# Exchange of the first rounding copies of W and V between the scalar and vector engines at kernel start

A Trainium2 kernel in raw Bass, reviewed for correctness before it was run.

## The reference

~~~python
import numpy as np
import jax
import jax.numpy as jnp
def _softmax(x, axis=-1):
    return jax.nn.softmax(x, axis=axis)
def _gelu(x):
    return jax.nn.gelu(x, approximate=True)
def _silu(x):
    return jax.nn.silu(x)
def _sigmoid(x):
    return jax.nn.sigmoid(x)
def _layernorm(x, axis=-1, eps=1e-05):
    m = jnp.mean(x, axis=axis, keepdims=True)
    v = jnp.var(x, axis=axis, keepdims=True)
    return (x - m) / jnp.sqrt(v + eps)
def _scatter_add(tgt, idx, src, axis=0):
    return tgt.at[idx].add(src)
def _segment_sum(src, seg, n):
    return jax.ops.segment_sum(src, seg, n)
kernel_name = 'mk_adaln_ffn_d1_seqx_r4_ea4fd5'
def setup_inputs(seed: int=0):
    np.random.seed(seed)
    _w = jnp.asarray
    def _rec_inputs():
        import jax
        import jax.numpy as jnp
        _rk = jax.random.key(seed)
        x = -0.000125 + 0.9999 * jax.random.normal(jax.random.fold_in(_rk, 1), (32, 64, 1024), jnp.float32)
        _lenS = 64 - jax.random.randint(jax.random.fold_in(_rk, 7), (32,), 0, max(1, 64 // 4) + 1, jnp.int32)
        _lenS2 = 64 - jax.random.randint(jax.random.fold_in(_rk, 8), (32,), 0, max(1, 64 // 4) + 1, jnp.int32)
        itok_B_0_7 = jax.random.randint(jax.random.fold_in(_rk, 11), (32,), 0, 8, jnp.int32)
        return (x, itok_B_0_7)
    x, itok_B_0_7 = _rec_inputs()
    def _L0_cond_setup():
        import jax, jax.numpy as jnp
        import numpy as np
        TOP_K = 2
        LANG_BIAS = 5.0
        SCALING = 32.0 / 16.0
        LANGUAGE_PAD_ID = -1
        key = jax.random.key(seed)
        ks = jax.random.split(key, 6)
        B, T, D, O, E, R = (4, 512, 1024, 1024, 8, 16)
        x = jax.random.normal(ks[0], (B, T, D), dtype=jnp.float32)
        language_ids = jax.random.randint(ks[1], (B,), 0, E).astype(jnp.int64)
        W = jax.random.normal(ks[2], (O, D), dtype=jnp.float32) * (1.0 / np.sqrt(D))
        Wr = jax.random.normal(ks[3], (E, D), dtype=jnp.float32) * (1.0 / np.sqrt(D))
        A = jax.random.normal(ks[4], (E, R, D), dtype=jnp.float32) * (1.0 / np.sqrt(D))
        Bm = jax.random.normal(ks[5], (O, R), dtype=jnp.float32) * 0.0
        Bm = jnp.broadcast_to(Bm, (E, O, R)) + jax.random.normal(ks[5], (E, O, R), dtype=jnp.float32) * 0.02
        return {'x': x, 'language_ids': language_ids, 'W': W, 'Wr': Wr, 'A': A, 'B': Bm}
    _L0_cond_all = _L0_cond_setup()
    _L0_cond_in = {k: v for k, v in _L0_cond_all.items() if k in ('W', 'Wr', 'A', 'B')}
    del _L0_cond_all
    def _L0_ffn_setup():
        import jax, jax.numpy as jnp
        import numpy as np
        OUT, IN, RANK = (1024, 1024, 256)
        B, T = (4, 1024)
        key = jax.random.key(seed)
        kx, ku, ks, kv = jax.random.split(key, 4)
        x = jax.random.normal(kx, (B, T, IN), dtype=jnp.float32)
        U = jax.random.normal(ku, (OUT, RANK), dtype=jnp.float32) / np.sqrt(OUT)
        S = jax.random.uniform(ks, (RANK,), dtype=jnp.float32, minval=0.1, maxval=10.0)
        S = jnp.sort(S)[::-1]
        V = jax.random.normal(kv, (IN, RANK), dtype=jnp.float32) / np.sqrt(IN)
        return {'x': x, 'U': U, 'S': S, 'V': V}
    _L0_ffn_all = _L0_ffn_setup()
    _L0_ffn_in = {k: v for k, v in _L0_ffn_all.items() if k in ('U', 'S', 'V')}
    del _L0_ffn_all
    return {'x': x, 'itok_B_0_7': itok_B_0_7, 'L0_cond_W': _L0_cond_in['W'], 'L0_cond_Wr': _L0_cond_in['Wr'], 'L0_cond_A': _L0_cond_in['A'], 'L0_cond_B': _L0_cond_in['B'], 'L0_ffn_U': _L0_ffn_in['U'], 'L0_ffn_S': _L0_ffn_in['S'], 'L0_ffn_V': _L0_ffn_in['V']}
def reference(x, itok_B_0_7, L0_cond_W, L0_cond_Wr, L0_cond_A, L0_cond_B, L0_ffn_U, L0_ffn_S, L0_ffn_V):
    import jax
    import jax.numpy as jnp
    def _L0_cond_ref(x, language_ids, W, Wr, A, B):
        import jax, jax.numpy as jnp
        import numpy as np
        TOP_K = 2
        LANG_BIAS = 5.0
        SCALING = 32.0 / 16.0
        LANGUAGE_PAD_ID = -1
        base = jnp.einsum('btd,od->bto', x, W)
        E = Wr.shape[0]
        logits = jnp.einsum('btd,ed->bte', x.astype(jnp.float32), Wr.astype(jnp.float32))
        expert_targets = language_ids
        valid = expert_targets >= 0
        tgt = jnp.where(valid, expert_targets, 0)
        bias = jax.nn.one_hot(tgt, E, dtype=logits.dtype) * LANG_BIAS
        bias = jnp.where(valid[:, None], bias, 0.0)
        logits = logits + bias[:, None, :]
        topw, topi = jax.lax.top_k(logits, TOP_K)
        weights = jax.nn.softmax(topw, axis=-1)
        gates = jnp.sum(jax.nn.one_hot(topi, E, dtype=weights.dtype) * weights[..., None], axis=-2)
        gates = gates.astype(x.dtype)
        h = jnp.einsum('btd,erd->bter', x, A)
        lora_out = jnp.einsum('bter,bte,eor->bto', h, gates, B)
        return base + SCALING * lora_out
    def _L0_ffn_ref(x, U, S, V):
        import jax, jax.numpy as jnp
        import numpy as np
        OUT, IN, RANK = (1024, 1024, 256)
        B, T = (4, 1024)
        weight = U * S[None, :] @ V.T
        return jnp.einsum('bti,oi->bto', x, weight)
    x = x + _L0_ffn_ref(_L0_cond_ref(x, itok_B_0_7, L0_cond_W, L0_cond_Wr, L0_cond_A, L0_cond_B), L0_ffn_U, L0_ffn_S, L0_ffn_V)
    return x
_drawn_inputs = setup_inputs
def setup_inputs(seed=0):
    import zlib
    import numpy as np
    out = dict(_drawn_inputs(seed))
    spreads = {}
    factors = {'L0_cond_Wr': 4.052}
    for name, (base, spread) in spreads.items():
        noise = np.random.default_rng([zlib.crc32(name.encode()), seed]).standard_normal(out[name].shape)
        drawn = base * np.exp(spread * noise) if base else spread * noise
        out[name] = jnp.asarray(drawn.astype(out[name].dtype))
    for name, factor in factors.items():
        out[name] = (out[name] * factor).astype(out[name].dtype)
    return out
~~~

## The kernel before

This version passed the check below.

~~~python
from contextlib import ExitStack
import concourse.bass as bass
from concourse import mybir
F32 = mybir.dt.float32
F32R = mybir.dt.float32r
I32 = mybir.dt.int32
U32 = mybir.dt.uint32
ALU = mybir.AluOpType
ACT = mybir.ActivationFunctionType
LANG_BIAS = 5.0
SCALING = 32.0 / 16.0
def adaln_ffn(nc, xt, x, ids, VW, W, AW, B, U, S, out):
    P = 128
    TILES, _, DC, _ = xt.shape
    D = DC * P
    E = 8
    ER = AW.shape[2] - E
    R = ER // E
    OC, _, HQ = W.shape
    O = OC * P
    RANK = U.shape[1] * P
    MC = RANK // P
    BANK = 512
    HALF = D // BANK
    CPB = BANK // P
    LOG = ER
    Z0 = ER + E
    COLS = ER + E + RANK
    TCOLS = ER + E + P
    MH = HQ // P
    WRING = 4
    XTR = 4
    XR = 6
    GATE_STEPS = 7
    FINS = 4
    assert ER == P and O == D and DC == 2 * MH and RANK * 2 == BANK and COLS <= BANK
    x_v = x.rearrange("(g p) d -> g p d", p=P)
    out_v = out.rearrange("b t d -> (b t) d").rearrange("(g p) d -> g p d", p=P)
    with ExitStack() as ctx:
        def sb(name, shape, dt):
            return ctx.enter_context(nc.sbuf_tensor(name, shape, dt))
        def bank(name):
            return ctx.enter_context(nc.psum_tensor(name, [P, BANK], F32))
        def sem(name):
            return ctx.enter_context(nc.semaphore(name))
        x_all = sb("x_all", [P, XR, D], F32)
        xt_raw = sb("xt_raw", [P, XTR, DC, P], F32)
        xT_hi = sb("xT_hi", [P, XTR, DC, P], F32R)
        xT_lo = sb("xT_lo", [P, XTR, DC, P], F32R)
        vw_raw = sb("vw_raw", [P, OC, RANK + HQ], F32)
        w_raw = sb("w_raw", [P, OC, HQ], F32)
        w_hi = sb("w_hi", [P, WRING, HQ], F32R)
        w_lo = sb("w_lo", [P, WRING, HQ], F32R)
        v_hi = sb("v_hi", [P, OC, RANK], F32R)
        v_lo = sb("v_lo", [P, OC, RANK], F32R)
        aw_raw = sb("aw_raw", [P, DC, ER + E], F32)
        b_hi = sb("b_hi", [P, OC, ER], F32R)
        b_lo = sb("b_lo", [P, OC, ER], F32R)
        proj_hi = sb("proj_hi", [P, DC, COLS], F32R)
        proj_lo = sb("proj_lo", [P, DC, COLS], F32R)
        us_hi = sb("us_hi", [P, MC, O], F32R)
        us_lo = sb("us_lo", [P, MC, O], F32R)
        s_col = sb("s_col", [P, MC], F32)
        bv_hi = sb("bv_hi", [P, RANK], F32R)
        bv_lo = sb("bv_lo", [P, RANK], F32R)
        ident = sb("ident", [P, P], F32)
        ids_i = sb("ids_i", [P, TILES], I32)
        ids_f = sb("ids_f", [P, TILES], F32)
        iota_e = sb("iota_e", [P, E], F32)
        target = sb("target", [P, TILES, E], F32)
        logit = sb("logit", [P, E], F32)
        top = sb("top", [P, 8], F32)
        top_i = sb("top_i", [P, 8], U32)
        dtop = sb("dtop", [P, 2], F32)
        etop = sb("etop", [P, 2], F32)
        esum = sb("esum", [P, 1], F32)
        rsum = sb("rsum", [P, 1], F32)
        chosen = sb("chosen", [P, 2, E], F32)
        pick = sb("pick", [P, 2, E], F32)
        gate = sb("gate", [P, E], F32)
        gh = sb("gh", [P, 2, ER], F32)
        ghT_hi = sb("ghT_hi", [P, 2 * P], F32R)
        ghT_lo = sb("ghT_lo", [P, 2 * P], F32R)
        z_sb = sb("z_sb", [P, 2, P], F32)
        zs = sb("zs", [P, 5, P], F32)
        zh = w_hi[:, :, :].rearrange("p c n -> p (c n)")[:, 0:2 * 7 * P].rearrange("p (q j n) -> p q j n", q=2, j=7)
        zl = w_lo[:, :, :].rearrange("p c n -> p (c n)")[:, 0:2 * 7 * P].rearrange("p (q j n) -> p q j n", q=2, j=7)
        w_flat = w_raw[:, :, :].rearrange("p c n -> p (c n)")
        b_raw = w_flat[:, 0:OC * ER].rearrange("p (c n) -> p c n", c=OC)
        u_raw = w_flat[:, OC * ER:OC * ER + MC * O].rearrange("p (m o) -> p m o", m=MC)
        y = vw_raw[:, :, :].rearrange("p c n -> p (c n)")[:, 0:MC * O].rearrange("p (m o) -> p m o", m=MC)
        tsum = vw_raw[:, :, :].rearrange("p c n -> p (c n)")[:, MC * O:2 * MC * O].rearrange("p (j n) -> p j n", n=BANK)
        ups = vw_raw[:, :, :].rearrange("p c n -> p (c n)")[:, 2 * MC * O:2 * MC * O + 3 * BANK].rearrange(
            "p (j n) -> p j n", n=BANK)
        th = v_hi[:, :, :].rearrange("p c n -> p (c n)").rearrange("p (j n) -> p j n", n=BANK)
        tl = v_lo[:, :, :].rearrange("p c n -> p (c n)").rearrange("p (j n) -> p j n", n=BANK)
        pj = [bank("pj0"), bank("pj1")]
        fin = [bank(f"fin{n}") for n in range(FINS)]
        gt = bank("gt")
        zt = bank("zt")
        gt_both = gt[:, 0:2 * P]
        bv_ps = gt[:, RANK:2 * RANK]
        zt_v = zt[:, :].rearrange("p (m t n) -> p m t n", m=MC, t=2)
        vw_load = [sem(f"vw_load{k}") for k in range(OC)]
        vw_rest_load = sem("vw_rest_load")
        w_load = [sem(f"w_load{k}") for k in range(OC)]
        aw_load = sem("aw_load")
        b_load = sem("b_load")
        u_load = sem("u_load")
        s_load = sem("s_load")
        ids_load = sem("ids_load")
        xt_load = [sem(f"xt_load{j}") for j in range(XTR)]
        x_load = [sem(f"x_load{j}") for j in range(XR)]
        stored = [sem(f"stored{j}") for j in range(XR)]
        act_warm = sem("act_warm")
        const = sem("const")
        setup = sem("setup")
        w_hi_done = sem("w_hi_done")
        w_first_hi = sem("w_first_hi")
        w_lo_done = sem("w_lo_done")
        v_hi_done = sem("v_hi_done")
        v_lo_done = sem("v_lo_done")
        w_used = sem("w_used")
        aw_hi = sem("aw_hi")
        aw_lo = sem("aw_lo")
        b_hi_done = sem("b_hi_done")
        b_lo_done = sem("b_lo_done")
        p_ready = sem("p_ready")
        p_hi = sem("p_hi")
        p_lo = sem("p_lo")
        us_hi_done = sem("us_hi_done")
        us_lo_done = sem("us_lo_done")
        bv_done = sem("bv_done")
        bv_hi_done = sem("bv_hi_done")
        bv_lo_done = sem("bv_lo_done")
        xt_hi = sem("xt_hi")
        xt_lo = sem("xt_lo")
        pj_done = sem("pj_done")
        xt_used = sem("xt_used")
        gate_step = sem("gate_step")
        dtop_ready = sem("dtop_ready")
        exp_done = sem("exp_done")
        gh_done = sem("gh_done")
        gt_done = sem("gt_done")
        gt_hi = sem("gt_hi")
        gt_lo = sem("gt_lo")
        z_copied = sem("z_copied")
        zt_done = sem("zt_done")
        x22_copied = sem("x22_copied")
        sums_done = sem("sums_done")
        za_hi = sem("za_hi")
        za_lo = sem("za_lo")
        zb_hi = sem("zb_hi")
        zb_lo = sem("zb_lo")
        y_done = sem("y_done")
        tsum_done = sem("tsum_done")
        th_done = sem("th_done")
        tl_done = sem("tl_done")
        prod = sem("prod")
        u_copied = sem("u_copied")
        fin_read = sem("fin_read")
        side_add = sem("side_add")
        end_prod = sem("end_prod")
        end_read = sem("end_read")
        LAST = TILES - 1
        PAIRS = TILES // 2
        FAST = PAIRS - 2
        HEAD_PRODS = 2 * HALF
        PRODS = 7
        READS = 6
        ADDS = 3
        bank_a, bank_b, bank_c, bank_d = fin
        def w_chunk(i):
            return vw_raw[:, i // 2, RANK:RANK + HQ] if i % 2 == 0 else w_raw[:, i // 2, :]
        block = ctx.enter_context(nc.Block())
        @block.sync
        def _(sp):
            def load_w(k):
                sp.dma_start(w_raw[:, k, :], W[k, :, :]).then_inc(w_load[k], 16)
            def load_xt(t):
                if t >= XTR:
                    sp.wait_ge(xt_lo, t - XTR + 1)
                sp.dma_start(xt_raw[:, t % XTR, :, :], xt[t, :, :, :]).then_inc(xt_load[t % XTR], 16)
            def load_x(t):
                if t >= XR:
                    sp.wait_ge(stored[t % XR], 16 * (t // XR))
                sp.dma_start(x_all[:, t % XR, :], x_v[t, :, :]).then_inc(x_load[t % XR], 16)
            def store_head(t):
                sp.wait_ge(end_read, HALF * t + HALF)
                sp.dma_start(out_v[t, :, :], x_all[:, t % XR, :]).then_inc(stored[t % XR], 16)
            def store_pair(p):
                sp.wait_ge(fin_read, READS * (p - 1) + 6)
                sp.dma_start(out_v[2 * p, :, :], x_all[:, (2 * p) % XR, :]).then_inc(stored[(2 * p) % XR], 16)
                sp.wait_ge(side_add, ADDS * (p - 1) + 3)
                sp.dma_start(out_v[2 * p + 1, :, :], x_all[:, (2 * p + 1) % XR, :]).then_inc(stored[(2 * p + 1) % XR], 16)
            first = RANK + P
            sp.dma_start(vw_raw[:, 0, 0:first], VW[0, :, 0:first]).then_inc(vw_load[0], 16)
            load_w(0)
            load_w(1)
            for k in range(2, OC):
                sp.dma_start(vw_raw[:, k, :], VW[k, :, :]).then_inc(vw_load[k], 16)
                load_w(k)
                if k == 2:
                    sp.dma_start(ids_i[:, :], ids).then_inc(ids_load, 16)
                if k == 4:
                    sp.dma_start(aw_raw[:, :, :], AW).then_inc(aw_load, 16)
                if k == 5:
                    load_xt(0)
                if k == 6:
                    sp.wait_ge(w_lo_done, 4)
                    sp.dma_start(b_raw, B).then_inc(b_load, 16)
            for t in range(1, XTR):
                load_xt(t)
            sp.dma_start(s_col[:, :], S).then_inc(s_load, 16)
            sp.wait_ge(w_lo_done, 12)
            sp.dma_start(u_raw, U).then_inc(u_load, 16)
            for t in range(XR):
                load_x(t)
            for p in range(PAIRS):
                if 2 * p >= XR:
                    load_x(2 * p)
                    load_x(2 * p + 1)
                if 2 * p + XTR < TILES:
                    load_xt(2 * p + XTR)
                    load_xt(2 * p + 1 + XTR)
                if p == 2:
                    store_head(0)
                    store_head(1)
                if p >= 3:
                    store_pair(p - 2)
            p = PAIRS - 2
            sp.wait_ge(fin_read, READS * (p - 1) + 4)
            sp.dma_start(out_v[2 * p, :, 0:BANK], x_all[:, (2 * p) % XR, 0:BANK]).then_inc(stored[(2 * p) % XR], 16)
            sp.wait_ge(fin_read, READS * (p - 1) + 5)
            sp.wait_ge(side_add, ADDS * (p - 1) + 3)
            sp.dma_start(out_v[2 * p + 1, :, :], x_all[:, (2 * p + 1) % XR, :]).then_inc(stored[(2 * p + 1) % XR], 16)
            sp.wait_ge(fin_read, READS * (p - 1) + 6)
            sp.dma_start(out_v[2 * p, :, BANK:D], x_all[:, (2 * p) % XR, BANK:D]).then_inc(stored[(2 * p) % XR], 16)
            for n in range(5):
                t, lo, hi = ((LAST - 1, 0, BANK), (LAST - 1, BANK, D), (LAST, 0, BANK),
                             (LAST, BANK, BANK + BANK // 2), (LAST, BANK + BANK // 2, D))[n]
                sp.wait_ge(end_read, HEAD_PRODS + n + 1)
                sp.dma_start(out_v[t, :, lo:hi], x_all[:, t % XR, lo:hi]).then_inc(stored[t % XR], 16)
            for j in range(XR):
                n = len(range(j, TILES, XR)) + (2 if j == LAST % XR else 1 if j in ((LAST - 1) % XR, (LAST - 3) % XR) else 0)
                sp.wait_ge(stored[j], 16 * n)
        @block.gpsimd
        def _(pool):
            nc.gpsimd.memset(ident[:, :], 0.0).then_inc(const, 1)
            pool.wait_ge(const, 1)
            nc.gpsimd.affine_select(out=ident[:, :], in_=ident[:, :], compare_op=ALU.not_equal, fill=1.0,
                                    base=0, pattern=[[-1, P]], channel_multiplier=1).then_inc(const, 1)
            for e in range(E):
                nc.gpsimd.memset(iota_e[:, e:e + 1], float(e)).then_inc(const, 1)
            def split_x(t):
                pool.wait_ge(xt_hi, t + 1)
                nc.gpsimd.tensor_sub(xT_lo[:, t % XTR, :, :], xt_raw[:, t % XTR, :, :],
                                     xT_hi[:, t % XTR, :, :].bitcast(F32)).then_inc(xt_lo, 1)
            def make_tsum(j):
                if j == 1:
                    pool.wait_ge(tsum_done, 1)
                if j == 3:
                    pool.wait_ge(tsum_done, 2)
                a, b = ((y[:, 0, BANK:], y[:, 0, 0:BANK]), (y[:, 1, BANK:], tsum[:, 0, :]),
                        (y[:, 1, BANK:], y[:, 0, BANK:]), (y[:, 1, 0:BANK], tsum[:, 1, :]))[j]
                nc.gpsimd.tensor_sub(tsum[:, j, :], a, b).then_inc(tsum_done, 1)
            def side(t, n, j):
                cols = slice(n * BANK, (n + 1) * BANK)
                pool.wait_ge(x_load[t % XR], 16 * (t // XR + 1))
                nc.gpsimd.tensor_add(x_all[:, t % XR, cols], x_all[:, t % XR, cols], ups[:, j, :]).then_inc(side_add, 1)
            split_x(0)
            split_x(1)
            split_x(2)
            pool.wait_ge(us_lo_done, MC)
            split_x(3)
            for j in range(4):
                make_tsum(j)
            for p in range(1, PAIRS):
                if p < PAIRS - 1:
                    pool.wait_ge(gh_done, 2 * p + 2)
                    split_x(2 * p + 2)
                    split_x(2 * p + 3)
                if p >= 2:
                    pool.wait_ge(fin_read, READS * (p - 2) + 1)
                    side(2 * p - 1, 0, 1)
                    side(2 * p - 2, 1, 1)
                    pool.wait_ge(fin_read, READS * (p - 2) + 3)
                    side(2 * p - 1, 1, 2)
        @block.tensor
        def _(pe):
            def triple(dst, l_hi, l_lo, r_hi, r_lo, first, last, shared=False):
                nc.tensor.matmul(dst, l_hi, r_hi, start=first, stop=False, skip_group_check=shared)
                nc.tensor.matmul(dst, l_hi, r_lo, start=False, stop=False, skip_group_check=shared)
                return nc.tensor.matmul(dst, l_lo, r_hi, start=False, stop=last, skip_group_check=shared)
            def p_dst(h, m):
                j = MH * h + m
                return fin[j // 2][:, RANK * (j % 2):RANK * (j % 2 + 1)]
            def p_first():
                last = None
                pe.wait_ge(v_hi_done, 1)
                for m in range(MH):
                    if m == 0:
                        pe.wait_ge(w_first_hi, 1)
                    if m == 1:
                        pe.wait_ge(w_hi_done, 1)
                    cols = slice(m * P, (m + 1) * P)
                    nc.tensor.matmul(p_dst(0, m), w_hi[:, 0, cols], v_hi[:, 0, :], start=False, stop=False,
                                     skip_group_check=True)
                pe.wait_ge(v_lo_done, 1)
                for m in range(MH):
                    cols = slice(m * P, (m + 1) * P)
                    nc.tensor.matmul(p_dst(0, m), w_hi[:, 0, cols], v_lo[:, 0, :], start=False, stop=False,
                                     skip_group_check=True)
                pe.wait_ge(w_lo_done, 1)
                for m in range(MH):
                    cols = slice(m * P, (m + 1) * P)
                    last = nc.tensor.matmul(p_dst(0, m), w_lo[:, 0, cols], v_hi[:, 0, :], start=False, stop=True,
                                            skip_group_check=True)
                last.then_inc(w_used, 1)
            def p_chunk(i):
                k, h = divmod(i, 2)
                pe.wait_ge(w_lo_done, i + 1)
                if h == 0:
                    pe.wait_ge(v_lo_done, k + 1)
                for m in range(MH):
                    cols = slice(m * P, (m + 1) * P)
                    last = triple(p_dst(h, m), w_hi[:, i % WRING, cols], w_lo[:, i % WRING, cols],
                                  v_hi[:, k, :], v_lo[:, k, :], False, True, shared=True)
                    if k == OC - 1 and m % 2 == 1:
                        last.then_inc(p_ready, 1)
                if k < OC - 1:
                    last.then_inc(w_used, 1)
            def project(t):
                q, r = t % 2, t % XTR
                pe.wait_ge(xt_lo, t + 1)
                if t >= 2:
                    pe.wait_ge(gh_done, t - 1)
                    pe.wait_ge(z_copied, t - 1)
                for k in range(DC):
                    if t == 0 and k == 0:
                        pe.wait_ge(aw_lo, 1)
                    if t == 0 and k % 2 == 0:
                        pe.wait_ge(p_lo, k // 2 + 1)
                    last = triple(pj[q][:, 0:TCOLS], xT_hi[:, r, k, :], xT_lo[:, r, k, :],
                                  proj_hi[:, k, 0:TCOLS], proj_lo[:, k, 0:TCOLS], k == 0, k == DC - 1)
                    if t == 2 and k == MH:
                        mix(0)
                last.then_inc(pj_done, 1)
            def half_t(p):
                r = (2 * p) % XTR
                dst = zt_v[:, 1, :, :]
                for k in range(DC):
                    last = triple(dst, proj_hi[:, k, TCOLS:COLS], proj_lo[:, k, TCOLS:COLS],
                                  xT_hi[:, r:r + 2, k, :], xT_lo[:, r:r + 2, k, :], k == 0, False, shared=True)
                    if k == 2:
                        pe.wait_ge(z_copied, 2 * p + 2)
                        for t in range(2):
                            nc.tensor.matmul(zt_v[:, 0, t, :], z_sb[:, t, :], ident[:, :], start=False, stop=False,
                                             is_transpose=True, skip_group_check=True)
                last.then_inc(xt_used, 1)
            def zt_free(p):
                if p >= 1:
                    pe.wait_ge(za_lo, p)
                if p == 1:
                    pe.wait_ge(zb_lo, 1)
                if p >= 2:
                    pe.wait_ge(sums_done, 4 * (p - 1))
            def transpose_gh(p):
                pe.wait_ge(gh_done, 2 * p + 2)
                if p >= 1:
                    pe.wait_ge(gt_lo, p)
                for t in range(2):
                    last = nc.tensor.transpose(gt[:, t * P:(t + 1) * P], gh[:, t, :], ident[:, :])
                last.then_inc(gt_done, 1)
            def mix(p):
                if p == 0:
                    pe.wait_ge(bv_lo_done, 1)
                pe.wait_ge(gt_lo, p + 1)
                for m in range(MC):
                    cols = slice(m * P, (m + 1) * P)
                    last = triple(zt[:, 2 * m * P:2 * (m + 1) * P], bv_hi[:, cols], bv_lo[:, cols],
                                  ghT_hi[:, :], ghT_lo[:, :], False, True, shared=True)
                last.then_inc(zt_done, 1)
            def product(p, dst, x, y_hi, y_lo, first, last):
                q = p % 2
                triple(dst[:, :], zh[:, q, x, :], zl[:, q, x, :], y_hi, y_lo, first, last, shared=True).then_inc(prod, 1)
            def us(m, n):
                cols = slice(n * BANK, (n + 1) * BANK)
                return us_hi[:, m, cols], us_lo[:, m, cols]
            def t_of(j):
                return th[:, j, :], tl[:, j, :]
            def free_bank(p, end_count, read_count):
                if p == 1:
                    pe.wait_ge(end_read, end_count)
                else:
                    pe.wait_ge(fin_read, READS * (p - 2) + read_count)
            def p1(p):
                pe.wait_ge(za_lo, p + 1)
                free_bank(p, 1, 4)
                product(p, bank_a, 0, *us(0, 0), True, False)
            def p6(p):
                pe.wait_ge(zb_lo, p + 1)
                free_bank(p, 2, 1)
                product(p, bank_b, 4, *t_of(1), True, True)
            def p7(p):
                free_bank(p, 3, 5)
                product(p, bank_c, 5, *t_of(2), True, False)
            def p5(p):
                free_bank(p, 4, 6)
                product(p, bank_d, 3, *t_of(0), True, False)
            def p2(p):
                pe.wait_ge(u_copied, p)
                product(p, bank_a, 1, *us(1, 0), False, True)
            def p4(p):
                pe.wait_ge(fin_read, READS * (p - 1) + 2)
                product(p, bank_c, 2, *t_of(3), False, True)
            def p3(p):
                pe.wait_ge(fin_read, READS * (p - 1) + 3)
                product(p, bank_d, 6, *us(1, 1), False, True)
            def first_part(p):
                if p == 1:
                    pe.wait_ge(tl_done, 2)
                p1(p)
                p6(p)
                p7(p)
                p5(p)
                p2(p)
            def second_part(p):
                p4(p)
                p3(p)
            def expand(q, dst, x, lo, hi):
                for m in range(MC):
                    last = triple(dst[:, 0:hi - lo], zh[:, q, x + m, :], zl[:, q, x + m, :],
                                  us_hi[:, m, lo:hi], us_lo[:, m, lo:hi], m == 0, m == MC - 1)
                last.then_inc(end_prod, 1)
            def make_bv():
                pe.wait_ge(b_lo_done, 1)
                for c in range(OC):
                    last = triple(bv_ps, b_hi[:, c, :], b_lo[:, c, :], v_hi[:, c, :], v_lo[:, c, :],
                                  c == 0, c == OC - 1)
                last.then_inc(bv_done, 1)
            zero_cols = nc.const_aps.tensor(0.0, [P, P], F32).bitcast(F32R)
            zero_row = nc.const_aps.tensor(0.0, [P, BANK], F32).bitcast(F32R)
            for n in range(7):
                nc.tensor.matmul(fin[n % FINS][:, :], zero_cols, zero_row, start=True, stop=True)
            p_first()
            for i in range(1, 2 * OC):
                p_chunk(i)
            pe.wait_ge(const, 2)
            project(0)
            make_bv()
            project(1)
            half_t(0)
            transpose_gh(0)
            for p in range(1, PAIRS):
                project(2 * p)
                if p >= 3:
                    second_part(p - 2)
                project(2 * p + 1)
                if p == 1:
                    pe.wait_ge(us_lo_done, MC)
                    pe.wait_ge(za_lo, 1)
                    expand(0, bank_a, 0, 0, BANK)
                    expand(0, bank_b, 0, BANK, D)
                    pe.wait_ge(zb_lo, 1)
                    expand(0, bank_c, MC, 0, BANK)
                    expand(0, bank_d, MC, BANK, D)
                else:
                    first_part(p - 1)
                transpose_gh(p)
                zt_free(p)
                half_t(p)
                mix(p)
            p = PAIRS - 2
            q = (PAIRS - 1) % 2
            second_part(p)
            pe.wait_ge(za_lo, PAIRS)
            pe.wait_ge(fin_read, READS * (p - 1) + 1)
            expand(q, bank_b, 0, 0, BANK)
            pe.wait_ge(fin_read, READS * (p - 1) + 4)
            expand(q, bank_a, 0, BANK, D)
            pe.wait_ge(zb_lo, PAIRS)
            pe.wait_ge(fin_read, READS * (p - 1) + 5)
            expand(q, bank_c, MC, 0, BANK)
            pe.wait_ge(fin_read, READS * (p - 1) + 6)
            expand(q, bank_d, MC, BANK, BANK + BANK // 2)
            pe.wait_ge(end_read, HEAD_PRODS + 1)
            expand(q, bank_b, MC, BANK + BANK // 2, D)
        @block.scalar
        def _(act):
            def split_w(i):
                k, h = divmod(i, 2)
                if i == 0:
                    act.wait_ge(vw_rest_load, 16)
                    nc.scalar.copy(w_hi[:, 0, P:HQ], w_chunk(0)[:, P:HQ]).then_inc(w_hi_done, 1)
                    return
                if h == 1:
                    act.wait_ge(w_load[k], 16)
                if i >= WRING:
                    act.wait_ge(w_used, i - WRING + 1)
                nc.scalar.copy(w_hi[:, i % WRING, :], w_chunk(i)).then_inc(w_hi_done, 1)
            def split_v(k):
                act.wait_ge(vw_load[k], 16)
                nc.scalar.copy(v_hi[:, k, :], vw_raw[:, k, 0:RANK]).then_inc(v_hi_done, 1)
            def split_p(b):
                act.wait_ge(p_ready, b + 1)
                nc.scalar.copy(proj_hi[:, 2 * b:2 * b + 2, Z0:COLS],
                               fin[b][:, :].rearrange("p (c n) -> p c n", c=2)).then_inc(p_hi, 1)
            def split_x(t):
                act.wait_ge(xt_load[t % XTR], 16 * (t // XTR + 1))
                if t >= XTR:
                    act.wait_ge(xt_used, (t - XTR) // 2 + 1)
                nc.scalar.copy(xT_hi[:, t % XTR, :, :], xt_raw[:, t % XTR, :, :]).then_inc(xt_hi, 1)
            def split_us(m):
                nc.scalar.copy(us_hi[:, m, :], y[:, m, :]).then_inc(us_hi_done, 1)
            def make_y(m):
                nc.scalar.activation(y[:, m, :], u_raw[:, m, :], ACT.Copy, scale=s_col[:, m:m + 1]).then_inc(y_done, 1)
            def split_t(b):
                act.wait_ge(tsum_done, 2 * b + 2)
                nc.scalar.copy(th[:, 2 * b:2 * b + 2, :], tsum[:, 2 * b:2 * b + 2, :]).then_inc(th_done, 1)
            def zh_free(p):
                if p == 2:
                    act.wait_ge(end_prod, HEAD_PRODS)
                if p >= 3:
                    act.wait_ge(prod, PRODS * (p - 2))
            def split_za(p):
                act.wait_ge(zt_done, p + 1)
                zh_free(p)
                nc.scalar.copy(zh[:, p % 2, 0:MC, :], zt_v[:, :, 0, :]).then_inc(za_hi, 1)
            def split_zb_plain(p):
                act.wait_ge(za_lo, p + 1)
                nc.scalar.copy(zh[:, p % 2, MC:2 * MC, :], zt_v[:, :, 1, :]).then_inc(zb_hi, 1)
            def copy_x22(p):
                if p >= 2:
                    act.wait_ge(zb_lo, p)
                nc.scalar.copy(zs[:, 0, :], zt_v[:, 1, 1, :]).then_inc(x22_copied, 1)
            def split_zb(p):
                act.wait_ge(sums_done, 4 * (p - 1) + 4)
                nc.scalar.copy(zh[:, p % 2, 2:7, :], zs[:, :, :]).then_inc(zb_hi, 1)
            def copy_u(p):
                act.wait_ge(prod, PRODS * (p - 1) + 1)
                if p >= 2:
                    act.wait_ge(fin_read, READS * (p - 2) + 1)
                nc.scalar.copy(ups[:, 0, :], bank_a[:, :]).then_inc(u_copied, 1)
            def split_gh(p):
                act.wait_ge(gt_done, p + 1)
                nc.scalar.copy(ghT_hi[:, :], gt_both).then_inc(gt_hi, 1)
            def copy_z(t):
                act.wait_ge(gate_step, GATE_STEPS * t + 1)
                nc.scalar.copy(z_sb[:, t % 2, :], pj[t % 2][:, Z0:TCOLS]).then_inc(z_copied, 1)
            def exp_top(s):
                act.wait_ge(dtop_ready, s + 1)
                nc.scalar.activation(etop[:, :], dtop[:, :], ACT.Exp, accum_out=esum[:, :]).then_inc(exp_done, 1)
            def pair(p):
                split_za(p - 1)
                if p == 1:
                    split_zb_plain(0)
                else:
                    copy_x22(p - 1)
                    split_zb(p - 1)
                copy_z(2 * p)
                exp_top(2 * p)
                if p < PAIRS - 1:
                    split_x(2 * p + 2)
                if p == 1:
                    split_t(0)
                copy_z(2 * p + 1)
                exp_top(2 * p + 1)
                if p >= 2:
                    copy_u(p - 1)
                if p < PAIRS - 1:
                    split_x(2 * p + 3)
                if p == 1:
                    split_t(1)
                split_gh(p)
            first = RANK + P
            act.dma_start(vw_raw[:, 0, first:], VW[0, :, first:]).then_inc(vw_rest_load, 16)
            act.dma_start(vw_raw[:, 1, :], VW[1, :, :]).then_inc(vw_load[1], 16)
            act.wait_ge(const, 2 + E)
            nc.scalar.activation(esum[:, :], iota_e[:, 0:1], ACT.Exp).then_inc(act_warm, 1)
            act.wait_ge(act_warm, 1)
            for i in range(2 * OC):
                if i % 2 == 0:
                    split_v(i // 2)
                split_w(i)
                if i == OC:
                    act.wait_ge(aw_load, 16)
                    nc.scalar.copy(proj_hi[:, :, 0:Z0], aw_raw[:, :, :]).then_inc(aw_hi, 1)
                if i == OC + 2:
                    split_x(0)
                if i == OC + 4:
                    act.wait_ge(b_load, 16)
                    nc.scalar.copy(b_hi[:, :, :], b_raw).then_inc(b_hi_done, 1)
                if i == OC + 6:
                    split_x(1)
            for b in range(FINS):
                split_p(b)
            copy_z(0)
            exp_top(0)
            split_x(2)
            act.wait_ge(s_load, 16)
            act.wait_ge(u_load, 16)
            make_y(0)
            act.wait_ge(bv_done, 1)
            nc.scalar.activation(bv_hi[:, :], bv_ps, ACT.Copy, scale=SCALING).then_inc(bv_hi_done, 1)
            act.wait_ge(y_done, 1)
            split_us(0)
            make_y(1)
            copy_z(1)
            exp_top(1)
            act.wait_ge(y_done, 2)
            split_us(1)
            split_x(3)
            split_gh(0)
            for p in range(1, PAIRS):
                pair(p)
            split_za(PAIRS - 1)
            split_zb_plain(PAIRS - 1)
        @block.vector
        def _(dve):
            def split_w(i):
                if i == 0:
                    dve.wait_ge(w_first_hi, 1)
                dve.wait_ge(w_hi_done, i + 1)
                nc.vector.tensor_sub(w_lo[:, i % WRING, :], w_chunk(i),
                                     w_hi[:, i % WRING, :].bitcast(F32)).then_inc(w_lo_done, 1)
            def split_v(k):
                dve.wait_ge(v_hi_done, k + 1)
                nc.vector.tensor_sub(v_lo[:, k, :], vw_raw[:, k, 0:RANK], v_hi[:, k, :].bitcast(F32)).then_inc(v_lo_done, 1)
            def split_p(b):
                dve.wait_ge(p_hi, b + 1)
                nc.vector.tensor_sub(proj_lo[:, 2 * b:2 * b + 2, Z0:COLS],
                                     fin[b][:, :].rearrange("p (c n) -> p c n", c=2),
                                     proj_hi[:, 2 * b:2 * b + 2, Z0:COLS].bitcast(F32)).then_inc(p_lo, 1)
            def split_us(m):
                dve.wait_ge(us_hi_done, m + 1)
                nc.vector.tensor_sub(us_lo[:, m, :], y[:, m, :], us_hi[:, m, :].bitcast(F32)).then_inc(us_lo_done, 1)
            def make_target():
                dve.wait_ge(ids_load, 16)
                dve.wait_ge(const, 2 + E)
                nc.vector.tensor_copy(ids_f[:, :], ids_i[:, :]).then_inc(setup, 1)
                dve.wait_ge(setup, 1)
                nc.vector.tensor_tensor(
                    target[:, :, :],
                    ids_f[:, :].rearrange("p (t o) -> p t o", o=1).to_broadcast([P, TILES, E]),
                    iota_e[:, :].rearrange("p (o e) -> p o e", o=1).to_broadcast([P, TILES, E]),
                    ALU.is_equal).then_inc(setup, 1)
            def gates_top(s):
                q = s % 2
                n = GATE_STEPS * s
                dve.wait_ge(pj_done, s + 1)
                nc.vector.scalar_tensor_tensor(logit[:, :], target[:, s, :], LANG_BIAS, pj[q][:, LOG:LOG + E],
                                               ALU.mult, ALU.add).then_inc(gate_step, 1)
                nc.vector.drain()
                nc.vector.max(top[:, :], logit[:, :]).then_inc(gate_step, 1)
                nc.vector.drain()
                nc.vector.tensor_scalar(dtop[:, :], top[:, 0:2], top[:, 0:1], None, ALU.subtract).then_inc(dtop_ready, 1)
                nc.vector.max_index(top_i[:, :], top[:, :], logit[:, :]).then_inc(gate_step, 1)
                dve.wait_ge(gate_step, n + 3)
                nc.vector.tensor_tensor(chosen[:, :, :],
                                        iota_e[:, :].rearrange("p (o e) -> p o e", o=1).to_broadcast([P, 2, E]),
                                        top_i[:, 0:2].rearrange("p (j o) -> p j o", o=1).to_broadcast([P, 2, E]),
                                        ALU.is_equal).then_inc(gate_step, 1)
            def gates_apply(s):
                q = s % 2
                n = GATE_STEPS * s
                dve.wait_ge(exp_done, s + 1)
                nc.vector.reciprocal(rsum[:, :], esum[:, :]).then_inc(gate_step, 1)
                dve.wait_ge(gate_step, n + 4)
                nc.vector.tensor_tensor(pick[:, :, :], chosen[:, :, :],
                                        etop[:, :].rearrange("p (j o) -> p j o", o=1).to_broadcast([P, 2, E]),
                                        ALU.mult).then_inc(gate_step, 1)
                dve.wait_ge(gate_step, n + 6)
                nc.vector.tensor_add(gate[:, :], pick[:, 0, :], pick[:, 1, :]).then_inc(gate_step, 1)
                dve.wait_ge(gate_step, n + 7)
                nc.vector.scalar_tensor_tensor(gh[:, q, :].rearrange("p (e r) -> p e r", e=E),
                                               pj[q][:, 0:ER].rearrange("p (e r) -> p e r", e=E), rsum[:, :],
                                               gate[:, :].rearrange("p (e o) -> p e o", o=1).to_broadcast([P, E, R]),
                                               ALU.mult, ALU.mult).then_inc(gh_done, 1)
            def split_gh(p):
                dve.wait_ge(gt_hi, p + 1)
                nc.vector.tensor_sub(ghT_lo[:, :], gt_both, ghT_hi[:, :].bitcast(F32)).then_inc(gt_lo, 1)
            def split_t(b):
                dve.wait_ge(th_done, b + 1)
                nc.vector.tensor_sub(tl[:, 2 * b:2 * b + 2, :], tsum[:, 2 * b:2 * b + 2, :],
                                     th[:, 2 * b:2 * b + 2, :].bitcast(F32)).then_inc(tl_done, 1)
            def split_za(p):
                dve.wait_ge(za_hi, p + 1)
                if 1 <= p < PAIRS - 1:
                    dve.wait_ge(x22_copied, p)
                nc.vector.tensor_sub(zl[:, p % 2, 0:MC, :], zt_v[:, :, 0, :],
                                     zh[:, p % 2, 0:MC, :].bitcast(F32)).then_inc(za_lo, 1)
            def split_zb_plain(p):
                dve.wait_ge(zb_hi, p + 1)
                nc.vector.tensor_sub(zl[:, p % 2, MC:2 * MC, :], zt_v[:, :, 1, :],
                                     zh[:, p % 2, MC:2 * MC, :].bitcast(F32)).then_inc(zb_lo, 1)
            def sums(p):
                n = 4 * (p - 1)
                nc.vector.tensor_add(zs[:, 1, :], zt_v[:, 0, 1, :], zs[:, 0, :]).then_inc(sums_done, 1)
                dve.wait_ge(sums_done, n + 1)
                nc.vector.tensor_sub(zs[:, 2, :], zs[:, 1, :], zt_v[:, 0, 0, :]).then_inc(sums_done, 1)
                dve.wait_ge(sums_done, n + 2)
                nc.vector.tensor_sub(zs[:, 3, :], zs[:, 0, :], zs[:, 2, :]).then_inc(sums_done, 1)
                nc.vector.tensor_sub(zs[:, 4, :], zt_v[:, 1, 0, :], zs[:, 2, :]).then_inc(sums_done, 1)
            def split_zb(p):
                dve.wait_ge(zb_hi, p + 1)
                nc.vector.tensor_sub(zl[:, p % 2, 2:7, :], zs[:, :, :],
                                     zh[:, p % 2, 2:7, :].bitcast(F32)).then_inc(zb_lo, 1)
            def up(p, j):
                if j == 1:
                    dve.wait_ge(u_copied, p)
                dve.wait_ge(prod, PRODS * (p - 1) + j + 1)
                if p >= 2:
                    dve.wait_ge(side_add, ADDS * (p - 2) + 1 + j)
                if j == 2:
                    dve.wait_ge(fin_read, READS * (p - 1) + 1)
                nc.vector.tensor_add(ups[:, j, :], (bank_b if j == 1 else bank_c)[:, :], ups[:, j - 1, :]).then_inc(fin_read, 1)
            def residual(p, src, after, t, n):
                cols = slice(n * BANK, (n + 1) * BANK)
                dve.wait_ge(x_load[t % XR], 16 * (t // XR + 1))
                dve.wait_ge(prod, PRODS * (p - 1) + after)
                nc.vector.tensor_add(x_all[:, t % XR, cols], src[:, :], x_all[:, t % XR, cols]).then_inc(fin_read, 1)
            def xb1(p):
                residual(p, bank_d, 4, 2 * p + 1, 1)
            def xa0(p):
                residual(p, bank_a, 5, 2 * p, 0)
            def xb0(p):
                dve.wait_ge(side_add, ADDS * (p - 1) + 1)
                residual(p, bank_c, 6, 2 * p + 1, 0)
            def xa1(p):
                dve.wait_ge(side_add, ADDS * (p - 1) + 2)
                residual(p, bank_d, 7, 2 * p, 1)
            def residual_end(n, src, t, lo, hi):
                dve.wait_ge(x_load[t % XR], 16 * (t // XR + 1))
                dve.wait_ge(end_prod, n + 1)
                nc.vector.tensor_add(x_all[:, t % XR, lo:hi], src[:, 0:hi - lo], x_all[:, t % XR, lo:hi]).then_inc(end_read, 1)
            def pair(p):
                split_za(p - 1)
                if p == 1:
                    split_zb_plain(0)
                else:
                    sums(p - 1)
                    split_zb(p - 1)
                if p >= 3:
                    xb0(p - 2)
                    xa1(p - 2)
                gates_top(2 * p)
                gates_apply(2 * p)
                gates_top(2 * p + 1)
                gates_apply(2 * p + 1)
                if p == 1:
                    residual_end(0, bank_a, 0, 0, BANK)
                    residual_end(1, bank_b, 0, BANK, D)
                    residual_end(2, bank_c, 1, 0, BANK)
                    residual_end(3, bank_d, 1, BANK, D)
                    split_gh(p)
                    split_t(0)
                    split_t(1)
                else:
                    up(p - 1, 1)
                    up(p - 1, 2)
                    xb1(p - 1)
                    xa0(p - 1)
                    split_gh(p)
            dve.wait_ge(vw_load[0], 16)
            nc.vector.tensor_copy(w_hi[:, 0, 0:P], w_chunk(0)[:, 0:P]).then_inc(w_first_hi, 1)
            for i in range(2 * OC):
                if i % 2 == 0:
                    split_v(i // 2)
                split_w(i)
                if i == OC - 2:
                    make_target()
                if i == OC:
                    dve.wait_ge(aw_hi, 1)
                    nc.vector.tensor_sub(proj_lo[:, :, 0:Z0], aw_raw[:, :, :],
                                         proj_hi[:, :, 0:Z0].bitcast(F32)).then_inc(aw_lo, 1)
            dve.wait_ge(b_hi_done, 1)
            nc.vector.tensor_sub(b_lo[:, :, :], b_raw, b_hi[:, :, :].bitcast(F32)).then_inc(b_lo_done, 1)
            for b in range(FINS):
                split_p(b)
            dve.wait_ge(setup, 2)
            gates_top(0)
            gates_apply(0)
            dve.wait_ge(bv_hi_done, 1)
            nc.vector.scalar_tensor_tensor(bv_lo[:, :], bv_ps, SCALING, bv_hi[:, :].bitcast(F32),
                                           ALU.mult, ALU.subtract).then_inc(bv_lo_done, 1)
            split_us(0)
            gates_top(1)
            gates_apply(1)
            split_us(1)
            split_gh(0)
            for p in range(1, PAIRS):
                pair(p)
            p = PAIRS - 2
            split_za(PAIRS - 1)
            xb0(p)
            split_zb_plain(PAIRS - 1)
            xa1(p)
            residual_end(HEAD_PRODS, bank_b, LAST - 1, 0, BANK)
            residual_end(HEAD_PRODS + 1, bank_a, LAST - 1, BANK, D)
            residual_end(HEAD_PRODS + 2, bank_c, LAST, 0, BANK)
            residual_end(HEAD_PRODS + 3, bank_d, LAST, BANK, BANK + BANK // 2)
            residual_end(HEAD_PRODS + 4, bank_b, LAST, BANK + BANK // 2, D)
def kernel(**inputs):
    import numpy as np
    import concourse.bacc as bacc
    from concourse.bass_utils import run_bass_kernel_spmd
    P = 128
    x = np.ascontiguousarray(inputs["x"])
    NB, SEQ, D = x.shape
    TILES, DC = NB * SEQ // P, D // P
    A, Wr, B, U, S, V = (np.asarray(inputs[n]) for n in
                         ("L0_cond_A", "L0_cond_Wr", "L0_cond_B", "L0_ffn_U", "L0_ffn_S", "L0_ffn_V"))
    E, R, _ = A.shape
    O, RANK = V.shape
    OC = O // P
    W = np.asarray(inputs["L0_cond_W"]).reshape(P, OC, D)
    x2 = x.reshape(NB * SEQ, D)
    laid = {
        "xt": x2.reshape(TILES, P, DC, P).transpose(0, 3, 2, 1),
        "x": x2,
        "ids": np.repeat(np.asarray(inputs["itok_B_0_7"]), SEQ).reshape(TILES, P).T,
        "VW": np.concatenate([V.reshape(P, OC, RANK), W[:, :, :D // 2]], axis=2).transpose(1, 0, 2),
        "W": W[:, :, D // 2:].transpose(1, 0, 2),
        "AW": np.concatenate([A.reshape(E * R, D).T, Wr.T], axis=1).reshape(DC, P, E * R + E).transpose(1, 0, 2),
        "B": B.reshape(E, P, O // P, R).transpose(1, 2, 0, 3).reshape(P, O // P, E * R),
        "U": U.reshape(O, RANK // P, P).transpose(2, 1, 0),
        "S": S.reshape(RANK // P, P).T,
    }
    nc = bacc.Bacc("TRN2", target_bir_lowering=False, num_devices=1)
    arrays, args = {}, []
    for name, a in laid.items():
        a = np.ascontiguousarray(a)
        arrays["in_" + name] = a
        args.append(nc.dram_tensor("in_" + name, a.shape, mybir.dt.from_np(a.dtype), kind="ExternalInput").ap())
    out = nc.dram_tensor("out", x.shape, F32, kind="ExternalOutput")
    adaln_ffn(nc, *args, out.ap())
    result = run_bass_kernel_spmd(nc, [arrays], core_ids=[0])
    return result.results[0]["out"]
~~~

## The change

The first matmuls need two rounded operands: the first 128 columns of W chunk 0 and the whole of V chunk 0. The change has the scalar engine round the W columns and the vector engine round V chunk 0. Both copies wait for the first DMA and can run side by side. The remaining V chunks stay on the scalar engine, and the semaphore totals stay as they were.

~~~diff
--- before.py
+++ after.py
@@ -578,10 +578,12 @@
             act.dma_start(vw_raw[:, 1, :], VW[1, :, :]).then_inc(vw_load[1], 16)
             act.wait_ge(const, 2 + E)
             nc.scalar.activation(esum[:, :], iota_e[:, 0:1], ACT.Exp).then_inc(act_warm, 1)
             act.wait_ge(act_warm, 1)
+            act.wait_ge(vw_load[0], 16)
+            nc.scalar.copy(w_hi[:, 0, 0:P], w_chunk(0)[:, 0:P]).then_inc(w_first_hi, 1)
             for i in range(2 * OC):
-                if i % 2 == 0:
+                if i % 2 == 0 and i > 0:
                     split_v(i // 2)
                 split_w(i)
                 if i == OC:
                     act.wait_ge(aw_load, 16)
@@ -762,9 +764,9 @@
                     xb1(p - 1)
                     xa0(p - 1)
                     split_gh(p)
             dve.wait_ge(vw_load[0], 16)
-            nc.vector.tensor_copy(w_hi[:, 0, 0:P], w_chunk(0)[:, 0:P]).then_inc(w_first_hi, 1)
+            nc.vector.tensor_copy(v_hi[:, 0, :], vw_raw[:, 0, 0:RANK]).then_inc(v_hi_done, 1)
             for i in range(2 * OC):
                 if i % 2 == 0:
                     split_v(i // 2)
                 split_w(i)
~~~

## The check

The check is the build for the chip, then a run in the instruction-level simulator with its race detector on. The run must end, and the outputs must be finite and agree with the reference within bounds. The ways it can end:

A. it passes
B. a data race: two accesses to the same memory (SBUF, PSUM or DRAM) that nothing orders, a PSUM bank conflict among them
C. a semaphore race: a wait that different increments can meet, or an increment or clear that is not ordered with a wait and can change what the wait sees
D. deadlock or hang: instructions wait on each other for ever, whether the build finds the cycle, the simulator stops, or the run times out
E. NaN or inf turns up in an output or on the way
F. wrong values: finite, but they differ from the reference by more than the check allows
G. a read of memory that was never written or still holds another tile's data, or an access out of bounds
H. the build refuses the kernel: no space, an operand or instruction that the hardware rules do not allow, or a check of the builder such as low-precision accumulation
I. the chip stops the program with an error

## The review, before the run

**What moved.** `w_hi[:, 0, 0:P]` with `w_first_hi` goes from the vector to the scalar engine. `v_hi[:, 0, :]` with the first `v_hi_done` goes from the scalar to the vector engine. The loop guard `if i % 2 == 0 and i > 0` removes the scalar copy of V chunk 0.

**`v_hi_done`, the place that deserves the least trust.** Before, all eight increments came from one in-order engine, so value k+1 meant chunks 0..k were rounded. Now the vector engine posts one and the scalar engine posts seven, from `split_v(1)` to `split_v(7)`. The total is still 8, but a value no longer identifies its producer.

The question is whether anything orders the vector increment before the scalar engine's first one. The scalar stream up to that point runs as follows:
- It waits on `const`, `act_warm` and `vw_load[0]`, then copies the W columns.
- `split_w(0)` waits on `vw_rest_load`.
- `split_w(1)` waits on `w_load[0]`. The `w_used` wait needs `i >= WRING` = 4, so it does not apply.
- `split_v(1)` waits on `vw_load[1]`, then increments `v_hi_done`.

The producers of those semaphores are DMAs, gpsimd and the scalar engine itself. None is a vector instruction. The first scalar wait that depends on vector work is `w_used` at i = 4, which comes after `split_v(1)` has incremented.

The two increments are therefore unordered, and two waits for value 1 are exposed:
- `p_first` does `pe.wait_ge(v_hi_done, 1)` and then reads `v_hi[:, 0, :]`. The scalar increment for chunk 1 can satisfy it while chunk 0 is unwritten.
- The vector engine's `split_v(0)` waits for 1 before reading `v_hi[:, 0, :]`. The same foreign increment can satisfy it before its own copy has completed. The Trainium skill page "VectorE: DVE Perf Modes" says same-engine program order does not protect a read after write, so that wait matters.

In the likely schedule the vector copy wins easily. It needs only `vw_load[0]`, while the scalar engine does three copies and waits for three more DMAs. Values would then be right, but timing is not an ordering. A detector that asks which increments can meet a wait should object. The old code kept `w_first_hi` apart from `w_hi_done` for this same two-engine situation; the new code does not do so for V.

**Later `v_hi_done` waits.** `split_v(k)` with k ≥ 1 waits for k+1. The vector engine has already issued its own increment, and the scalar increments arrive in order. Reaching k+1 needs the vector one plus k scalar ones, or k+1 scalar ones, so chunk k is rounded either way.

**`w_first_hi` and `w_hi_done`.** Each has one producer, the scalar engine. Matmul m = 0 waits for the first, m = 1 for the second. The vector `split_w(0)` waits for both. Safe.

**DMA inputs.** The first DMA covers columns 0 to RANK+P = 384 of VW chunk 0. That holds V (0:256) and the first 128 W columns. Both engines wait `vw_load[0] >= 16`. The remainder is guarded by `vw_rest_load`. Safe.

**Deadlock.** The new scalar wait is only on a DMA that SP issues unconditionally, and no cycle appears. The count reaches 8, which satisfies the largest wait in `split_v(7)`.

**Buffer reuse.** `th` overlays `v_hi`, but its write follows `tsum_done`, which follows `us_lo_done` from the vector engine. `zh` overlays `w_hi` far later. The two new copies write different tensors and only read `vw_raw`. Safe.

**PSUM.** Neither new copy touches it, and the zeroing matmuls and `start=False` accumulation are unchanged.

**Numerics and legality.** Both engines already wrote F32R outputs from F32 inputs in the passing version. Each `_lo` is computed from the actual `_hi`. Shapes match: 128 columns and RANK = 256 columns.

A 0.10, B 0.04, C 0.83, D 0.01, E 0.00, F 0.01, G 0.01, H 0.00, I 0.00

Forecast: C

## The result

The version failed with a semaphore race.

~~~text
SemaphoreRace: Activation (I-1547) increments semaphore 144:v_hi_done from 1 to 2 and is not ordered after DVE (I-1814)'s wait for it >= 1, which can be met by DVE (I-1812) (incremented it to 1) and also by this update: on hardware the wait may pass after either.
~~~

## The repair

A later version passed the same check. Against the failing version:

~~~diff
--- before.py
+++ after.py
@@ -118,6 +118,7 @@
         w_hi_done = sem("w_hi_done")
         w_first_hi = sem("w_first_hi")
         w_lo_done = sem("w_lo_done")
+        v_first_hi = sem("v_first_hi")
         v_hi_done = sem("v_hi_done")
         v_lo_done = sem("v_lo_done")
         w_used = sem("w_used")
@@ -297,7 +298,7 @@
                 return fin[j // 2][:, RANK * (j % 2):RANK * (j % 2 + 1)]
             def p_first():
                 last = None
-                pe.wait_ge(v_hi_done, 1)
+                pe.wait_ge(v_first_hi, 1)
                 for m in range(MH):
                     if m == 0:
                         pe.wait_ge(w_first_hi, 1)
@@ -627,7 +628,10 @@
                 nc.vector.tensor_sub(w_lo[:, i % WRING, :], w_chunk(i),
                                      w_hi[:, i % WRING, :].bitcast(F32)).then_inc(w_lo_done, 1)
             def split_v(k):
-                dve.wait_ge(v_hi_done, k + 1)
+                if k == 0:
+                    dve.wait_ge(v_first_hi, 1)
+                else:
+                    dve.wait_ge(v_hi_done, k)
                 nc.vector.tensor_sub(v_lo[:, k, :], vw_raw[:, k, 0:RANK], v_hi[:, k, :].bitcast(F32)).then_inc(v_lo_done, 1)
             def split_p(b):
                 dve.wait_ge(p_hi, b + 1)
@@ -765,7 +769,7 @@
                     xa0(p - 1)
                     split_gh(p)
             dve.wait_ge(vw_load[0], 16)
-            nc.vector.tensor_copy(v_hi[:, 0, :], vw_raw[:, 0, 0:RANK]).then_inc(v_hi_done, 1)
+            nc.vector.tensor_copy(v_hi[:, 0, :], vw_raw[:, 0, 0:RANK]).then_inc(v_first_hi, 1)
             for i in range(2 * OC):
                 if i % 2 == 0:
                     split_v(i // 2)
~~~

## Which parts matter

Each of these was run through the same check:

- only the part of the repair at lines 121 to 121 (from `v_hi_done = sem("v_hi_done")`) of the failing version: failed with a semaphore race, as before
- the repair without its part at lines 300 to 300 (from `pe.wait_ge(v_hi_done, 1)`) of the failing version: failed with a data race ("RaceCondition: Single-core race (core 0) / READ(v_hi) without proper synchronization with prior op WRITE(v_hi) which is DVE instruction #1, but this READ is only synchronized with DVE instructions through #0. / Prior Instruction I-1812 : DVE TensorCopy wait:S[vw_load0]>=16 out=[dt.float32r@v_hi_set:[[2048, 128], [1, 256]]] in=[dt.float32@vw_raw_set:[[6144, 128], [1, 256]]]  update:S[v_first_hi]++1")
- the repair without its part at lines 630 to 630 (from `dve.wait_ge(v_hi_done, k + 1)`) of the failing version: failed with a data race ("RaceCondition: Single-core race (core 0) / READ(v_hi) without proper synchronization with prior op WRITE(v_hi) which is DVE instruction #1, but this READ is only synchronized with DVE instructions through #0. / Prior Instruction I-1812 : DVE TensorCopy wait:S[vw_load0]>=16 out=[dt.float32r@v_hi_set:[[2048, 128], [1, 256]]] in=[dt.float32@vw_raw_set:[[6144, 128], [1, 256]]]  update:S[v_first_hi]++1")
- the repair without its part at lines 768 to 768 (from `nc.vector.tensor_copy(v_hi[:, 0, :], vw_raw[:, 0, 0:RANK]).then_inc(v_`) of the failing version: deadlocked ("DeadlockException: Deadlock detected! / simulate(): machine quiescent with 10 timeline(s) still parked — deadlock: /   core 0 I-1554: parked on SemWait { wait: SyncWait { sync_type: semaphore, id: 147, ant_name: Some("w_used"), wait_mode: sem_ge_imm, wait_value: Some(1), wait_reg: None }, receive_overhead_ns: 8 }")

## Why

**Fault.** The change gives `v_hi_done` two producers on two engines. The vector engine now posts one increment through `nc.vector.tensor_copy(v_hi[:, 0, :], vw_raw[:, 0, 0:RANK]).then_inc(v_hi_done, 1)`. The scalar engine posts seven, for chunks 1 to 7, because the guard `if i % 2 == 0 and i > 0:` skips chunk 0. The total is still 8, but a value of 1 no longer says which chunk is rounded.

**How the message arises.** A later tool text names I-1812 as the vector copy into `v_hi`. The only vector wait for `v_hi_done` at 1 is in `split_v(0)`, so that is I-1814. In the run the vector copy raised the semaphore to 1. The update from 1 to 2 is the scalar engine's first, so I-1547 belongs to the scalar `split_v(1)`.

Before that update the scalar engine waits on `const`, `act_warm`, `vw_load[0]`, `vw_rest_load`, `w_load[0]` and `vw_load[1]`. None of these comes from vector work. The first scalar wait that depends on it, `w_used` at i = 4, comes later. The scalar increment could therefore arrive first and release a wait meant for chunk 0.

The matrix engine's `pe.wait_ge(v_hi_done, 1)` in `p_first` is open by the same count. The message does not name it.

**Repair.** It gives chunk 0 its own semaphore, `v_first_hi`, with one producer. `v_hi_done` then has only the scalar producer with seven increments, and `split_v(k)` waits for k when k ≥ 1. Each value again stands for one set of chunks, so this cures the ordering and does not merely silence the check. The runs show that the parts need one another:

- The declaration alone still fails with the semaphore race.
- Without the `p_first` part, the matrix engine waits for a value that only scalar copies can supply. It reads chunk 0 with no order after the vector copy, and a data race is reported.
- Without the vector `split_v` part, the vector engine reads chunk 0 on the strength of a scalar increment, and a data race is reported. By count `split_v(7)` would also wait for 8 where only 7 are posted; the run stopped at the race, so that hang was not seen.
- Without the copy's part, nothing ever increments `v_first_hi`. In code order, `p_first` waits for it before the matmul that posts `w_used`. The vector `split_v(0)` waits for it too. The instruction the message shows is parked on `w_used` at 1, which matches the scalar `split_w(4)` and is a consequence further down.

The scalar copy of W columns under `w_first_hi`, and its `vw_load[0]` wait, stay unchanged in the passing version and have no part in the fault.

**Not settled.** Only the first violation is reported. By count the wait for 2 in `split_v(1)` could also be met by scalar chunks 1 and 2, since the scalar `split_v(2)` precedes the first `w_used` wait. Whether the checker would object there is not run.

## On a chip

It could do harm: if the scalar increment arrived first, the matrix engine, or the vector subtraction that forms `v_lo`, could read `v_hi` chunk 0 before it is written. The Trainium skill page "VectorE: DVE Perf Modes" reports stale same-engine reads on trn2 where no semaphore separates two vector operations. The code lets the vector copy start earlier, and it came first in the simulated run; how often a chip would lose this race is not shown.

## The review in hindsight

The review was right. The deciding step was listing every scalar wait before the scalar `split_v(1)` and finding that none comes from vector work: "The two increments are therefore unordered, and two waits for value 1 are exposed". It then kept the likely schedule apart from the guaranteed order, which is why it chose C and not a pass. One of its two exposed waits is the one in the tool message.

One step was thinner. The later `v_hi_done` waits were closed with "so chunk k is rounded either way". The review named two sets of increments that reach k+1, but it asked only whether the data is ready, not whether the checker would object to the two sets. By count, the wait for 2 can be met by the vector copy plus chunk 1, or by chunks 1 and 2; whether the checker would object there was not run. This did not affect the forecast.

## What to carry to other kernels

When a piece of work moves to another engine, check every counting semaphore it increments, even if the total stays the same. If two unordered engines now increment it, ask which increments can meet each wait. The repair here gave the moved piece its own semaphore, made the readers of that piece wait for it, and lowered the remaining thresholds by the one increment that left the count. Check for each remaining wait whether its reader also needs the moved piece; if it does, it must be ordered after the moved piece too, for example by a wait on the new semaphore. Move producer and all waiters together: the partial repairs here ended in a semaphore race, two data races and a deadlock.
